# A change to a kernel

A Trainium2 kernel in raw Bass. Each change is traced through the code before it is run; then its result is given, and at the end why.

## The inputs

From the reference program:

~~~python
kernel_name = 'mk_gnn_ffn_d1_gnn_r8_ab3d14'
~~~

The reference program's inputs, by name, type and shape:

~~~text
x: float32 [12500, 256]
src: int32 [212500]
dst: int32 [212500]
L0_gnn_W: float32 [256, 256]
L0_gnn_att_src: float32 [4, 64]
L0_gnn_att_dst: float32 [4, 64]
L0_gnn_bias: float32 [256]
L0_gnn_ln_gamma: float32 [256]
L0_gnn_ln_beta: float32 [256]
L0_ffn_Wr: float32 [256, 8]
L0_ffn_br: float32 [8]
L0_ffn_W1: float32 [8, 256, 512]
L0_ffn_b1: float32 [8, 512]
L0_ffn_W2: float32 [8, 512, 256]
L0_ffn_b2: float32 [8, 256]
L0_ffn_gamma: float32 [256]
L0_ffn_beta: float32 [256]
~~~

## The kernel

This version passes the check below. Parts that the changes do not touch are left out, as marked.

~~~python
from contextlib import ExitStack
import math
import concourse.bass as bass
from concourse import mybir
F32 = mybir.dt.float32
BF16 = mybir.dt.bfloat16
I16 = mybir.dt.int16
I32 = mybir.dt.int32
U32 = mybir.dt.uint32
ALU = mybir.AluOpType
ACT = mybir.ActivationFunctionType
X = mybir.AxisListType.X
P = 128
TILES = 14
EARLY = 10
ACT_TILES = 4
CHUNK = TILES * P
GATHERS = TILES - 1
# ... lines 19 to 24 stand in the diff
PAIR_RING = 4
TOP16 = (1 << 15) - 1
NEG_SLOPE, LN_EPS, DEN_EPS = 0.2, 1e-5, 1e-16
ROOT_SEED = 1597463007.0
BIG = 1e30
CAPACITY_FACTOR = 1.25
GROUP = 512
def sure_rounds(chunks):
    return ((chunks | RING - 1) - 3) // RING
def sizes(N, E):
    chunks = -(-E // CHUNK)
    sure = sure_rounds(chunks)
    steps = chunks + N // P + 1
    steps = max(0, -(-(steps - 3 - sure * RING) // (RING * WALK))) * RING * WALK + sure * RING + 3
    blocks = -(-(N + P) // (2 * P)) * 2
    groups = -(-N // GROUP)
    return chunks, steps, blocks, groups
class At:
    def __init__(self, k, mul, off):
        self.k, self.mul, self.off = k, mul, off
    def number(self, lead=0):
        return self.k * self.mul + (self.off + lead)
    def slot(self, lead=0, ring=None):
        return (self.off + lead) % (ring or self.mul)
    def landed(self, dmas, lead=0, ring=None):
        ring = ring or self.mul
        return self.k * (16 * dmas * (self.mul // ring)) + 16 * dmas * ((self.off + lead) // ring + 1)
class Ticks:
    def __init__(self, sem, names, back):
        self.sem, self.names, self.back, self.at = sem, names.split(), back, 0
        assert len(set(self.names)) == len(self.names)
    def mark(self, name, ins):
        assert self.names[self.at % len(self.names)] == name, (name, self.names[self.at % len(self.names)])
        self.at += 1
        ins.then_inc(self.sem, 1)
    def value(self, name, at, lead=0):
        n = len(self.names)
        return at.k * (n * at.mul) + ((at.off + lead + self.back) * n + self.names.index(name) + 1)
    def wait(self, eng, name, at, lead=0):
        eng.wait_ge(self.sem, self.value(name, at, lead))
    def skip(self, eng, names, at):
        i = self.names.index(names[0])
        assert self.names[i:i + len(names)] == list(names) and self.at % len(self.names) == i
        eng.wait_ge(self.sem, self.value(names[0], at) - 1)
        eng.sem_inc(self.sem, len(names))
        self.at += len(names)
    def credit(self, eng, ahead=(), rounds=0):
        full = self.back - (rounds or bool(ahead))
        self.at = self.names.index(ahead[0]) if ahead else 0
        eng.sem_inc(self.sem, len(self.names) * full + self.at)
    def rest(self, eng, ahead, then=None):
        n, a = self.names.index(then[0]) if then else len(self.names), self.at
        assert self.names[a - len(ahead):a] == list(ahead)
        if a < n:
            eng.wait_ge(self.sem, len(self.names) * (self.back - 1) + a)
            eng.sem_inc(self.sem, n - a)
        self.at = n if then else 0
def build(nc, x, src_t, dst, W, att_src, att_dst, g_bias, g_gamma, g_beta, Wr, br, W1, b1, W2, b2,
          f_gamma, f_beta, out, N, E):
    D = x.shape[1]
    H, C = att_src.shape
    NE, _, F = W1.shape
    KD, KF = D // P, F // P
    chunks, STEPS, BLOCKS, GROUPS = sizes(N, E)
    SURE = sure_rounds(chunks)
    HC1 = H * (C + 1)
    ONE, AS, AD = HC1, HC1 + 1, HC1 + 1 + H
    TW = AD + H
    R5 = 1 + H
    SR = R5 * TILES
    SHIFT, HAS = HC1, HC1 + H
    AW = HAS + 1
    SCHED = 256
    assert N + 2 * P <= TOP16
    assert STEPS + 8 <= SCHED and SR <= P and D == H * C
    QB = GROUP // P
    PAIRS = BLOCKS // 2
    PAIR = 2 * P
    LOADED = PAIRS // PAIR_RING * PAIR_RING + 3
    SCHED_AT = (3 * PAIR_RING, 9 * PAIR_RING, 11 * PAIR_RING)
    assert PAIRS >= 12 * PAIR_RING and LOADED * 2 <= BLOCKS + ROWS_RING - 1
    QL = -(-(N - (GROUPS - 1) * GROUP) // P)
    XO_ROWS = (GROUPS + 1) * GROUP
    with ExitStack() as ctx:
        def sb(name, shape, dt=F32):
            return ctx.enter_context(nc.sbuf_tensor(name, shape, dt))
        def sem(name):
            return ctx.enter_context(nc.semaphore(name))
        bank = [ctx.enter_context(nc.psum_tensor(f"bank{i}", [P, 512], F32)) for i in range(8)]
        table = nc.dram_tensor("table", [BLOCKS * P, TW], F32, kind="Internal").ap()
        dst16 = nc.dram_tensor("dst16", [chunks * CHUNK], I16, kind="Internal").ap()
        x_src = nc.dram_tensor("x_src", [chunks * P, D], F32, kind="Internal").ap()
        x_mid = nc.dram_tensor("x_mid", [XO_ROWS, D], F32, kind="Internal").ap()
# ... lines 118 to 122 left out
        zeros = sb("zeros", [P, D])
        g_aff = sb("g_aff", [P, 3, D])
        f_aff = sb("f_aff", [P, 2, D])
# ... lines 126 to 138 left out
        step_tab = sb("step_tab", [1, 2, SCHED], I32)
        w_tab = sb("w_tab", [P, SCHED])
        tot_i = sb("tot_i", [1, 2], I32)
        turn = sb("turn", [1, 5])
        idx = [sb(f"idx{i}", [P, TILES], I32) for i in range(RING)]
        dst_s = sb("dst_s", [SR, 2, P], I16)
        dst_b = sb("dst_b", [P, 2, CHUNK], I16)
        tab_w = sb("tab_w", [P, RING, TW])
        x_w = sb("x_w", [P, RING, D])
# ... lines 148 to 152 left out
        rows = sb("rows", [P, RING, TILES, TW])
# ... lines 154 to 159 left out
        sel = sb("sel", [P, RING])
        mask = sb("mask", [P, RING])
        newseg = sb("newseg", [SR, 2, P + 1])
# ... lines 163 to 173 left out
        adsh = sb("adsh", [P, RING, 2 * H])
# ... lines 175 to 180 left out
        acc = sb("acc", [P, AW])
        carry = sb("carry", [1, AW])
# ... lines 183 to 190 left out
        mpen = sb("mpen", [P, RING])
# ... lines 192 to 197 left out
        x_o = sb("x_o", [P, 2, D + 2])
# ... lines 199 to 215 left out
        flat_rows = rows[:, :, :, :].rearrange("p a t c -> p (a t c)")
        flat_oh = oh[:, :, :, :].rearrange("p a t n -> p (a t n)")
        def part(flat, at, *shape):
            names = "abcd"[:len(shape)]
            assert at + math.prod(shape) <= flat.shape[1]
# ... lines 221 to 224 left out
        row_out = part(flat_msg, n_in, PAIR_RING, 2, TW)
# ... lines 226 to 229 left out
        assert 2 * TILES * HC1 - 2 * QB * D >= max(TILES * HC1, 2 * KF * GROUP)
        slot_size, n_w = TILES * TW, 2 * KD * F
        EP = chunks * TILES
        wide = flat_rows[:, 0:EP].bitcast(I32)
        x_idx = flat_oh[:, 0:chunks * TILES].bitcast(I32)
# ... lines 235 to 240 stand in the diff
        w2_sb = part(flat_rows, slot_size + n_w, 2, KF, D)
        fo = part(flat_rows, slot_size + 2 * n_w, 2, QB, D)
        fxT = part(flat_rows, 3 * slot_size, 2, KD, GROUP)
        assert 3 * QB * D <= slot_size and slot_size + 2 * n_w + 2 * QB * D <= 3 * slot_size
        s_w = sem("s_w")
# ... lines 246 to 249 left out
        s_pad = sem("s_pad")
        s_sched = sem("s_sched")
        s_wide = sem("s_wide")
        s_narrow = sem("s_narrow")
        s_dst16 = sem("s_dst16")
        s_idx = [sem(f"s_idx{i}") for i in range(RING)]
        s_dst = [sem(f"s_dst{i}") for i in range(2)]
        s_rows = [sem(f"s_rows{i}") for i in range(RING)]
        s_win = [sem(f"s_win{i}") for i in range(RING)]
# ... lines 259 to 265 stand in the diff
        s_fw1 = [[sem(f"s_fw1_{i}_{half}") for half in range(2)] for i in range(2)]
        s_fb1 = sem("s_fb1")
        s_fw2 = sem("s_fw2")
        s_fx = [sem(f"s_fx{i}") for i in range(3)]
        s_stored = sem("s_stored")
        s_const = sem("s_const")
        s_pool = sem("s_pool")
# ... lines 273 to 275 left out
        s_nested = sem("s_nested")
        s_granted = sem("s_granted")
        s_dve_held = sem("s_dve_held")
        s_sp_held = sem("s_sp_held")
# ... lines 280 to 284 left out
        dve2 = Ticks(sem("dve2"), """
            EDGE_V self_z ZE self_l LE SEL* D MASK* DMIN self_d LAST_HI* LAST_R* LAST_MID* MPEN* LAST_LO* st_m msg0 mv_m msg1 msg2 msg3 r_t msg4
            wcur^ r_sc newseg^ r_mn node^ r_d1 r_d pen^ NODE_V* RUNMAX^ NOHAS* LASTMAX^ MTILE* ohT0^ MNODE* AD* MAXSELF* ohT^ ZN*
# ... lines 288 to 290 left out
        act2 = Ticks(sem("act2"), """oh_b* we we_act carry msgs0 asrc^ msgs rexp acc carried oh* xrow xT wself selfm ln2 y2 lhs ln1 y1 xln xrstd""", 6)
        pe2 = Ticks(sem("pe2"), "nodemax* agg lT^ xrow xT lastT^ turned^ expand* carry half router", 6)
        fin = At(0, 1, 0)
# ... lines 294 to 329 left out
        pads = [(r, min(P, XO_ROWS - r)) for r in range(N, XO_ROWS, P)]
        block = ctx.enter_context(nc.Block())
        def row(v):
            return v.rearrange("(a d) -> a d", a=1)
        def head_cols(ap):
            return ap.rearrange("p (h c) -> p h c", h=H)
        def over(ap, n):
            return ap.unsqueeze(len(ap.shape)).to_broadcast([*ap.shape, n])
        def hold(eng, counted):
            eng.sem_inc(counted, 1)
        def four(k, step):
            for j in range(RING):
                step(At(k, RING, j + 1), -2, 5)
        def far_rounds(eng, total, step, long=False):
            with eng.If(total > SURE * RING + 3):
                with eng.Fori(SURE, (STEPS - 3) // RING, WALK) as far:
                    with eng.If(far * RING + 3 < total):
                        with nc.Fori(far, far + WALK, engines=[eng.engine], hint_back_edge=long) as k:
                            with eng.If(k * RING + 3 < total):
                                four(k, step)
                        hold(eng, s_nested)
        def walk(eng, total, step, long=False):
            for j in range(-4, 1):
                step(At(0, RING, j), -j, 5)
            with nc.Fori(0, SURE, engines=[eng.engine], hint_back_edge=long) as k:
                four(k, step)
            hold(eng, s_nested)
            far_rounds(eng, total, step, long)
        def among(lo, hi):
            return [lo <= lag <= hi for lag in (-2, -1, 0, 1, 2, 3, 4, 5)]
        def behind(total):
            return [At(total // RING, RING, j) for j in (1, 2, 3)]
# ... lines 362 to 377 stand in the diff
            eng.wait_ge(s_setup, N_SETUP)
            return eng.value_load(tot_i[0:1, 0:1], min_val=SURE * RING + 3, max_val=STEPS)
        @block.sync
        def _(sp):
            sp.dma_start(wx[:, :, 0:D], W.rearrange("(k p) n -> p k n", p=P)).then_inc(s_w, 16)
            def load_pair(at, lead):
                sp.dma_start(x_in[:, at.slot(lead), :, :],
                             x[bass.ds(at.number(lead) * PAIR, PAIR), :].rearrange("(p b) d -> p b d", b=2))\
                  .then_inc(s_x[at.slot(lead)], 16)
            for b in range(3):
                load_pair(At(0, PAIR_RING, 0), b)
            sp.wait_ge(s_setup, 1)
            sp.dma_start(first[:, 0:chunks],
                         dst[0:chunks * CHUNK].rearrange("(a c e) -> a c e", a=1, e=CHUNK)[:, :, 0],
                         allow_slow_non_contiguous=True).then_inc(s_sched, 16)
            for i, v in enumerate((g_bias, g_gamma, g_beta)):
# ... lines 394 to 401 stand in the diff
                sp.dma_start(table[bass.ds(at.number(lead) * PAIR, PAIR), :].rearrange("(p b) c -> p b c", b=2),
                             row_out[:, at.slot(lead), :, :]).then_inc(s_tab[at.slot(lead)], 16)
            def store_x(i):
                landed = sum(p.stop - p.start for p in x_parts[i % x_ring:i + 1:x_ring])
                sp.wait_ge(s_xrow[i % x_ring], 16 * landed)
                hold(sp, s_sp_held)
                sp.dma_start(*x_rows_out(x_parts[i])).then_inc(s_xsrc[i % x_ring], 16)
            def pair(at, more, stores=True):
                if more:
                    p1_pe.wait(sp, "T*", at, -2)
                    hold(sp, s_sp_held)
                    p1_dve.wait(sp, "stats*", at, -2)
                    hold(sp, s_sp_held)
                    load_pair(at, 3)
# ... lines 416 to 422 stand in the diff
                    pair(at, True)
            def load_edges(at):
                slot = at.slot(1)
                c = sp.value_load(step_tab[0:1, 1, bass.ds(at.number(5), 1)], min_val=0, max_val=chunks - 1)
                sp.dma_start(idx[slot][:, :], src_t[bass.ds(c * P, P), :]).then_inc(s_idx[slot], 16)
            def load_dst(slot, c):
                sp.dma_start(dst_s[:, slot, :], dst16.rearrange("(t o e) -> t o e", o=1, e=P)
                             [bass.ds(c * TILES, TILES), :, :].to_broadcast([TILES, R5, P])).then_inc(s_dst[slot], 16)
                sp.dma_start(dst_b[:, slot, :], dst16.rearrange("(a e) -> a e", e=CHUNK)
                             [bass.ds(c, 1), :].to_broadcast([P, CHUNK])).then_inc(s_dst[slot], 16)
            def load_window(at, lead):
                slot = at.slot(lead)
                w = sp.value_load(step_tab[0:1, 0, bass.ds(at.number(lead), 1)], min_val=0, max_val=N)
                sp.dma_start(tab_w[:, slot, :], table[bass.ds(w, P), :]).then_inc(s_win[slot], 16)
                sp.dma_start(x_w[:, slot, :], x[bass.ds(w, P), :]).then_inc(s_win[slot], 16)
            def load_x(slot, c):
                sp.dma_start(xe[:, slot, :], x_src[bass.ds(c * P, P), :]).then_inc(s_xe[slot], 16)
            def step(at, lo, hi):
                before, prev, own, ahead, far, to_row, to_turn, to_load = among(lo, hi)
                if to_load:
                    dve2.wait(sp, "xstat", at, -1)
                    hold(sp, s_sp_held)
                    pe2.wait(sp, "xT", at, -1)
                    hold(sp, s_sp_held)
                    load_x(at.slot(5, 2), sp.value_load(step_tab[0:1, 1, bass.ds(at.number(5), 1)],
                                                        min_val=0, max_val=chunks - 1))
                if ahead:
                    sp.wait_ge(s_rows[at.slot(1)], rows_landed(at, 1))
                    hold(sp, s_sp_held)
                    load_edges(at)
                if far:
                    dve2.wait(sp, "ohT^", at)
                    hold(sp, s_sp_held)
                    load_dst(at.slot(0, 2), sp.value_load(step_tab[0:1, 1, bass.ds(at.number(4), 1)],
                                                          min_val=0, max_val=chunks - 1))
                if prev:
                    sp.wait_ge(s_mid, at.k * (16 * RING) + 16 * (at.off + 1))
                    hold(sp, s_sp_held)
                if prev:
                    dve2.wait(sp, "xmid", at)
                    hold(sp, s_sp_held)
                    w = sp.value_load(step_tab[0:1, 0, bass.ds(at.number(-1), 1)], min_val=0, max_val=N)
                    sp.dma_start(x_mid[bass.ds(w, P), :], x_o[:, at.slot(-1, 2), 0:D]).then_inc(s_mid, 16)
                    if ahead:
                        load_window(at, 3)
            sp.sem_inc(s_mid, 32)
            for at in each_pair(0, PAIR_RING):
                pair(at, True, at.off > 0)
            pairs(PAIR_RING, 2 * PAIR_RING)
            sp.dma_start(wide, dst[0:P * EP].rearrange("(p e) -> p e", p=P)).then_inc(s_wide, 16)
            pairs(2 * PAIR_RING, SCHED_AT[1])
            sp.wait_ge(s_narrow, 1)
            hold(sp, s_sp_held)
            sp.dma_start(dst16[0:P * EP].rearrange("(p e) -> p e", p=P), narrow).then_inc(s_dst16, 16)
            pairs(SCHED_AT[1], PAIRS // PAIR_RING * PAIR_RING)
            total = steps_to_run(sp)
            for j in range(RING):
                c = sp.value_load(step_tab[0:1, 1, j:j + 1], min_val=0, max_val=chunks - 1)
                sp.dma_start(idx[j][:, :], src_t[bass.ds(c * P, P), :]).then_inc(s_idx[j], 16)
            for at in each_pair(PAIRS // PAIR_RING * PAIR_RING, PAIRS):
                pair(at, False)
            store_pair(each_pair(PAIRS - 1, PAIRS)[0], 0)
            sp.wait_ge(s_dst16, 16)
            hold(sp, s_sp_held)
            for j in range(2):
                load_dst(j, sp.value_load(step_tab[0:1, 1, j:j + 1], min_val=0, max_val=chunks - 1))
# ... lines 489 to 505 stand in the diff
                sp.dma_start(fx[:, at.slot(lead), :, :],
                             x_mid[bass.ds(at.number(lead) * GROUP, GROUP), :].rearrange("(q p) d -> p q d", p=P))\
                  .then_inc(s_fx[at.slot(lead)], 16)
            dve2.wait(sp, MSGS[-1], last, -2)
            hold(sp, s_sp_held)
            act2.wait(sp, "msgs", last, -2)
            hold(sp, s_sp_held)
            load_group(At(0, 3, 0), 0)
            load_group(At(0, 3, 0), 1)
            step(last, -2, 0)
            step(over_last, -2, -1)
            for slot in range(RING):
                for sem_, n in ((s_idx, (total + (RING - 1 + RING - 1 - slot)) // RING * 16),
                                (s_win, (total + (1 + RING - 1 - slot)) // RING * 32)):
                    sp.wait_ge(sem_[slot], n)
                    hold(sp, s_sp_held)
            for slot in range(2):
                sp.wait_ge(s_dst[slot], (total + (1 + 2 - slot)) // 2 * 32)
                hold(sp, s_sp_held)
                sp.wait_ge(s_xe[slot], (total + (RING - slot)) // 2 * 16)
                hold(sp, s_sp_held)
            sp.wait_ge(s_setup, N_PICKED)
            picked = [sp.value_load(top_ii[0:1, i:i + 1], min_val=0, max_val=NE - 1) for i in range(2)]
            for i, e in enumerate(picked):
# ... lines 530 to 535 left out
            for i, e in enumerate(picked):
                sp.dma_start(w2_sb[:, i, :, :],
                             W2[bass.ds(e, 1), :, :].rearrange("o (k p) f -> p (o k) f", p=P)).then_inc(s_fw2, 16)
                sp.dma_start(b2_sb[:, i, :], b2[bass.ds(e, 1), :].to_broadcast([P, D])).then_inc(s_fw2, 16)
            sp.wait_ge(s_mid, (total + 2) * 16)
            hold(sp, s_sp_held)
            sp3.credit(sp)
            with sp.Fori(0, (GROUPS - 1) // 6) as k:
                for j in range(6):
                    at3, at2 = At(k * 2, 3, j), At(k * 3, 2, j)
                    dve3.wait(sp, "out", at2, -1)
                    hold(sp, s_sp_held)
                    load_group(at3, 2)
                    dve3.wait(sp, "out", at2)
                    hold(sp, s_sp_held)
                    sp.dma_start(out[bass.ds(at2.number() * GROUP, GROUP), :].rearrange("(q p) d -> p q d", p=P),
                                 fo[:, at2.slot(), :, :]).then_inc(s_stored, 16)
                    sp.wait_ge(s_stored, at2.k * 32 + 16 * (j + 1))
                    hold(sp, s_sp_held)
                    sp3.skip(sp, ["stored"], at2)
            last = At(0, 2, GROUPS - 1)
            dve3.wait(sp, "out", last)
            hold(sp, s_sp_held)
            tail = [(r, min(P, N - r)) for r in range((GROUPS - 1) * GROUP, N, P)]
            for q, (r, n) in enumerate(tail):
# ... lines 561 to 564 left out
        @block.gpsimd
        def _(pool):
            pool.iota(iota_col[:, :], [[0, 1]], base=0, channel_multiplier=1,
                      allow_small_or_imprecise_dtypes=True).then_inc(s_const, 1)
            pool.memset(ones[:, :], 1.0).then_inc(s_const, 1)
            pool.memset(eps[:, :], LN_EPS).then_inc(s_const, 1)
            pool.memset(zeros[:, :], 0.0).then_inc(s_const, 1)
            pool.memset(ident[:, :], 0.0).then_inc(s_const, 1)
# ... lines 573 to 602 stand in the diff
                pool.wait_ge(s_tab[j], 16 * (len(range(j, PAIRS, PAIR_RING)) + 1))
            pool.wait_ge(s_dst16, 16)
            def gather(at, lo, hi, repeated=False, cell=0):
# ... lines 606 to 613 stand in the diff
                if not first_row:
                    act2.wait(pool, "msgs", at, -3)
                    hold(pool, s_granted)
                    dve2.wait(pool, MSGS[-1], at, -3)
                    hold(pool, s_granted)
                if repeated and cell == 0:
                    pool.wait_ge(s_turn, at.k * (2 * RING) + 2 * (at.off - SURE * RING))
                    hold(pool, s_granted)
                if not first_row:
                    pe2.wait(pool, "expand*", at, -3)
                if repeated:
                    pool.tensor_tensor(turn[:, cell:cell + 1], turn[:, 2:3], turn[:, 2:3], ALU.add).then_inc(s_turn, 1)
                for t in range(GATHERS):
                    if t == FIRST_ROW:
                        if not first_row:
                            pe2.wait(pool, "lT^", at, -2)
                        if repeated:
                            pool.tensor_tensor(turn[:, cell + 1:cell + 2], turn[:, 2:3], turn[:, 2:3], ALU.add).then_inc(s_turn, 1)
                    pool.indirect_dma_start(rows[:, slot, t, :], None, table,
                                            bass.IndirectOffsetOnAxis(ap=idx[slot][:, t:t + 1], axis=0),
                                            bounds_check=None, oob_is_err=False).then_inc(s_rows[slot], 16)
            for n in range(-4, SURE * RING + 1):
                gather(At(0, RING, n), -n if n < 1 else -2, 5)
            pool.sem_inc(s_turn, 2)
            far_rounds(pool, total, lambda at, lo, hi: gather(at, lo, hi, repeated=True))
            gather(behind(total)[0], -2, 1, repeated=True, cell=3)
        @block.tensor
        def _(pe):
            pe.wait_ge(s_const, 6)
            pe.wait_ge(s_w, 16)
            for k in range(KD):
                pe.matmul(psW[:, 0:D], ones[:, :], wx[:, k, 0:D], start=(k == 0), stop=(k == KD - 1))
            p1_pe.credit(pe, ahead=["T*"])
            def transpose_pair(at, lead):
                pe.wait_ge(s_x[at.slot(lead)], at.landed(1, lead))
                p1_dve.wait(pe, "xT*", at, lead - 3)
                for b in range(2):
                    for k in range(KD):
                        mm = pe.transpose(psX[(at.off + lead) % 2][:, b, k, :],
                                          x_in[:, at.slot(lead), b, k * P:(k + 1) * P], ident[:, :])
                p1_pe.mark("T*", mm)
            transpose_pair(At(0, PAIR_RING, 0), 0)
# ... lines 656 to 661 left out
            def pair(at, more):
# ... lines 663 to 667 left out
                for b in range(2):
                    p1_act.wait(pe, ("lg0", "lg1")[b], at, -2)
                    for k in range(KD):
                        mm = pe.matmul(psH[at.off % 2 * 2 + b], xT[:, at.off % 2, b, k, :], wx[:, k, :],
                                       start=(k == 0), stop=(k == KD - 1))
                    p1_pe.mark(("R0", "R1")[b], mm)
            def pairs(begin, end):
                with pe.Fori(begin // PAIR_RING, end // PAIR_RING) as k:
                    for j in range(PAIR_RING):
                        pair(At(k, PAIR_RING, j), True)
            pairs(0, SCHED_AT[0])
# ... lines 679 to 681 left out
            pairs(SCHED_AT[0], SCHED_AT[1])
# ... lines 683 to 688 left out
            pairs(SCHED_AT[1], PAIRS // PAIR_RING * PAIR_RING)
            for at in each_pair(PAIRS // PAIR_RING * PAIR_RING, PAIRS):
                pair(at, at.number() < PAIRS - 1)
            p1_act.wait(pe, "lg1", each_pair(PAIRS - 1, PAIRS)[0])
            pe.matmul(bank[7][0:1, 0:D], zeros[:, 0:1], zeros[:, :], start=True, stop=False, skip_group_check=True)
            pe.matmul(bank[7][0:1, D:D + 1], zeros[:, 0:1], zeros[:, 0:1], start=False, stop=False,
                      skip_group_check=True)
            pe.matmul(psC[:, 0:D], zeros[:, 0:1], zeros[:, :], start=True, stop=True)
            pe.matmul(psC[:, D:], zeros[:, 0:1], zeros[:, 0:AW - D], start=True, stop=True)
            pe2.credit(pe, rounds=4)
            total = steps_to_run(pe)
            def step(at, lo, hi):
                s, q = at.slot(0, 2), at.slot(-1, 2)
                before, prev, own, ahead, far, to_row, to_turn, to_load = among(lo, hi)
# ... lines 703 to 740 left out
                if to_turn:
                    pe.wait_ge(s_xe[at.slot(4, 2)], at.landed(1, 4, 2))
                    dve2.wait(pe, MSGS[-1], at)
                    act2.wait(pe, "carry", at)
# ... lines 745 to 769 left out
                if prev:
                    dve2.wait(pe, "merged3", at)
                    act2.wait(pe, "carry", at)
# ... lines 773 to 776 left out
                if own:
                    act2.wait(pe, "acc", at)
# ... lines 779 to 781 left out
                if prev:
                    act2.wait(pe, "lhs", at)
                    dve2.wait(pe, "mv_m", at)
                    pe2.mark("router", pe.matmul(psZ, m_lhs[:, s:s + 1], x_o[:, s, 0:D + 1], start=False, stop=False,
# ... lines 786 to 788 left out
            walk(pe, total, step)
            ahead_of_last, last, over_last = behind(total)
            step(ahead_of_last, -2, 1)
            step(last, -2, 0)
            step(over_last, -2, -1)
# ... lines 794 to 850 left out
            pe.matmul(psZ, m_lhs[:, 0:1], x_o[:, 0, 0:D + 1], start=False, stop=False, skip_group_check=True)
# ... lines 852 to 857 left out
            pe.wait_ge(s_fwr, 64)
# ... lines 859 to 861 left out
            transpose_rows(At(0, 2, 0), 0)
            pe3.rest(pe, ["xT"])
            pe.wait_ge(s_setup, N_TOP)
            pe.matmul(bank[5][:, 0:2], ones[0:1, :], rt[0:1, WTOP, 0:2], start=True, stop=True).then_inc(s_once, 1)
            pe.wait_ge(s_setup, N_TOP + 1)
            with pe.Fori(0, (GROUPS - 1) // 2) as k:
                for j in range(2):
                    group(At(k, 2, j))
# ... lines 870 to 878 stand in the diff
            for j in range(PAIR_RING):
                act.sem_inc(s_tab[j], 16)
            act.wait_ge(s_pool, 7)
            def pair_rstd(at, lead):
                s = at.slot(lead)
                p1_dve.wait(act, "mv*", at, lead - 1)
                p1_act.mark("ln*", act.activation(y1[:, s, :, 0], mv1[:, s, :, 1], ACT.Ln, bias=eps[:, 0:1]))
                p1_act.wait(act, "ln*", at, lead - 1)
                p1_act.mark("rstd*", act.activation(y1[:, s, :, 1], y1[:, s, :, 0], ACT.Exp, scale=-0.5))
            def pair(at, more):
# ... lines 889 to 891 left out
                for b in range(2):
                    ps, y = psH[at.off % 2 * 2 + b], y1[:, s, b, 1:2]
                    p1_pe.wait(act, ("R0", "R1")[b], at)
                    p1_act.mark(("row0", "row1")[b],
                                act.activation(head_cols(row_out[:, s, b, 0:HC1])[:, :, 0:C], head_cols(ps[:, 0:D]),
                                               ACT.Copy, scale=y))
                    p1_act.mark(("lg0", "lg1")[b],
                                act.activation(row_out[:, s, b, AS:TW], ps[:, D:D + 2 * H], ACT.Copy, scale=y))
                if more:
                    pair_rstd(at, 1)
            pair_rstd(At(0, PAIR_RING, 0), 0)
            p1_act.rest(act, ["ln*", "rstd*"])
            with act.Fori(0, PAIRS // PAIR_RING) as k:
                for j in range(PAIR_RING):
# ... lines 906 to 915 stand in the diff
                before, prev, own, ahead, far, to_row, to_turn, to_load = among(lo, hi)
                def copy_one_hots(to):
                    half = TILES // 2
                    for i in range(2):
                        ins = act.activation(to[:, i * half:(i + 1) * half, :],
                                             psO[i].rearrange("p (t n) -> p t n", n=P), ACT.Copy)
                    return ins
                def messages(tiles, name):
                    for t in tiles:
                        for h in range(H):
                            ins = act.activation(head_cols(msg[:, s, t, :])[:, h, :],
                                                 head_cols(rows[:, at.slot(), t, 0:HC1])[:, h, :], ACT.Copy,
# ... lines 928 to 942 left out
                if before:
                    pe2.wait(act, "carry", at, -1)
                    act2.mark("carry", act.activation(carry[:, :], psC, ACT.Copy))
                else:
                    act2.skip(act, ["carry"], at)
# ... lines 948 to 952 left out
                if far:
# ... lines 954 to 956 left out
                    act2.mark("asrc^", act.activation(asrc[:, :].rearrange("p (t r) -> p t r", r=R5),
                                                      rows[:, at.slot(2), :, ONE:AD], ACT.Copy))
# ... lines 959 to 964 left out
                if prev:
# ... lines 966 to 969 left out
                    pe2.wait(act, "carry", at, -1)
                    act2.mark("acc", act.activation(acc[:, 0:HC1], psA, ACT.Copy))
                    act2.wait(act, "rexp", at)
                    act2.wait(act, "carry", at)
                    for h in range(H):
                        ins = act.activation(head_cols(r_c[:, :])[:, h, :], head_cols(carry[:, 0:HC1])[:, h, :],
                                             ACT.Copy, scale=r_f[:, h:h + 1])
                    act2.mark("carried", ins)
                else:
                    act2.skip(act, ["rexp", "acc", "carried"], at)
# ... lines 980 to 984 left out
                if to_row:
                    row13 = rows[:, at.slot(3), GATHERS, :]
# ... lines 987 to 1011 left out
                if prev:
                    dve2.wait(act, "mv_m", at)
                    act2.mark("ln2", act.activation(ln2[:, 2:3], x_o[:, s, D + 1:D + 2], ACT.Ln, bias=eps[:, 0:1]))
# ... lines 1015 to 1018 left out
                    act2.mark("lhs", act.activation(m_lhs[:, s:s + 1], mask[:, at.slot(-2):at.slot(-2) + 1], ACT.Copy,
# ... lines 1020 to 1033 left out
            walk(act, total, step)
            ahead_of_last, last, over_last = behind(total)
            step(ahead_of_last, -2, 1)
            step(last, -2, 0)
            step(over_last, -2, -1)
            fin_dve.wait(act, "mv_m", fin)
            fin_act.mark("ln2", act.activation(ln2[:, 2:3], x_o[:, 0, D + 1:D + 2], ACT.Ln, bias=eps[:, 0:1]))
# ... lines 1041 to 1044 left out
            fin_act.mark("lhs", act.activation(m_lhs[:, 0:1], mask[:, 2:3], ACT.Copy, scale=ln2[:, 3:4]))
# ... lines 1046 to 1058 left out
            with act.Fori(0, (GROUPS - 1) // 2) as k:
                for j in range(2):
                    group(At(k, 2, j), GROUP)
            group(At(0, 2, GROUPS - 1), QL * P)
        @block.vector
        def _(dve):
# ... lines 1065 to 1069 left out
            def prepare(at, lead):
# ... lines 1071 to 1073 left out
                p1_dve.mark("xT*", dve.tensor_copy(xT[:, (at.off + lead) % 2, :, :, :], psX[(at.off + lead) % 2]))
# ... lines 1075 to 1080 left out
                hold(dve, s_dve_held)
                for b in range(2):
                    ins = dve.bn_aggr(mv1[:, s, b, :], st1[:, s, b, :])
                p1_dve.mark("mv*", ins)
            def prepare_next(p):
# ... lines 1086 to 1091 stand in the diff
                                   att[:, :, :].unsqueeze(1).to_broadcast([P, KD, 2, D]), ALU.mult))
            link(dve.tensor_reduce(wx[:, :, D:], w_att[:, :, :, :].rearrange("p k i (h c) -> p k (i h) c", h=H), X, ALU.add))
            assert done[0] == N_ATT
            prepare(At(0, PAIR_RING, 0), 0)
            p1_dve.rest(dve, ["xT*", "stats*", "mv*"])
            dve.wait_ge(s_once, 1)
            link(dve.scalar_tensor_tensor(out=wx[:, :, :], in0=psW.unsqueeze(1).to_broadcast([P, KD, D + 2 * H]),
                                          scalar=-1.0 / D, in1=wx[:, :, :], op0=ALU.mult, op1=ALU.add))
            assert done[0] == N_WX
# ... lines 1101 to 1112 left out
            link(dve.tensor_tensor_scan(lows[:, 1, 1:256], lows[:, 0, 0:255], zeros[0:1, 0:255], 0.0, ALU.add, ALU.add))
            prepare_next(6)
            link(dve.scalar_tensor_tensor(out=lows[:, 2, :], in0=lows[:, 1, :], scalar=-float(P), in1=first[:, 0:256],
                                          op0=ALU.mult, op1=ALU.add))
            prepare_next(7)
            link(dve.tensor_scalar(tot_i[:, 0:1], lows[:, 1, chunks:chunks + 1], 0.0, None, ALU.add))
            prepare_next(8)
            link(dve.tensor_scalar(tot_i[:, 0:1], tot_i[:, 0:1], RING - 1, None, ALU.bitwise_or))
            assert done[0] == N_LOWS
            for p in range(9, SCHED_AT[0] + 1):
# ... lines 1123 to 1125 left out
            for half in range(2):
                col, p = s_col[:, half, :], SCHED_AT[0] + 1 + half * 9
                link(dve.tensor_scalar(col[:, 0:1], iota_col[:, :], float(half * P), None, ALU.add))
                prepare_next(p)
                link(dve.tensor_scalar(s_cmp[:, 0:chunks], s_both[:, 0, 0:chunks], col[:, 0:1], None, ALU.is_le))
                prepare_next(p + 1)
                link(dve.tensor_reduce(col[:, 1:2], s_cmp[:, 0:chunks], X, ALU.add))
# ... lines 1133 to 1135 left out
                link(dve.tensor_scalar(s_cmp[:, 0:chunks + 1], s_both[:, 0, 0:chunks + 1], col[:, 0:1], 1e9,
                                       ALU.is_gt, ALU.mult))
                prepare_next(p + 4)
                link(dve.tensor_tensor(s_cmp[:, 0:chunks + 1], s_cmp[:, 0:chunks + 1],
                                       s_both[:, 1, 0:chunks + 1], ALU.add))
                prepare_next(p + 5)
                link(dve.tensor_reduce(col[:, 2:3], s_cmp[:, 0:chunks + 1], X, ALU.min))
                prepare_next(p + 6)
                link(dve.scalar_tensor_tensor(out=col[:, 3:4], in0=col[:, 0:1], scalar=float(P), in1=col[:, 2:3],
                                              op0=ALU.mult, op1=ALU.add))
                prepare_next(p + 7)
                link(dve.tensor_scalar(s_out[:, 0, half:half + 1], col[:, 3:4], float(N), None, ALU.min))
                prepare_next(p + 8)
            for i in range(2):
                for half in range(2):
# ... lines 1151 to 1156 stand in the diff
            link(dve.tensor_copy(step_tab[:, :, :], psS[0:1, :].rearrange("p (a s) -> p a s", a=2)))
            prepare_next(SCHED_AT[1] + 2)
            link(dve.tensor_copy(w_tab[:, :], psS[:, 0:SCHED]))
            prepare_next(SCHED_AT[1] + 3)
            assert done[0] == N_SETUP
            with dve.Fori(SCHED_AT[1] // PAIR_RING + 1, PAIRS // PAIR_RING) as k:
                for j in range(PAIR_RING):
                    prepare(At(k, PAIR_RING, j), 1)
            for p in range(PAIRS // PAIR_RING * PAIR_RING, PAIRS - 1):
                prepare_next(p)
            dve.wait_ge(s_aff, 48)
            total = steps_to_run(dve)
            link(dve.tensor_copy(ident_b[:, :], ident[:, :]))
            dve2.credit(dve, rounds=4)
            def step(at, lo, hi, beside=None):
                s, q = at.slot(0, 2), at.slot(-1, 2)
                s4, q4, n4 = at.slot(), at.slot(-1), at.slot(1)
                before, prev, own, ahead, far, to_row, to_turn, to_load = among(lo, hi)
# ... lines 1175 to 1194 left out
                def message(name):
                    t = 2 * MSGS.index(name)
                    mark(own, name, lambda: dve.tensor_tensor(
                        msg[:, s, t:t + 2, :].rearrange("p t (h c) -> p t h c", h=H),
                        rows[:, s4, t:t + 2, 0:HC1].rearrange("p t (h c) -> p t h c", h=H),
# ... lines 1200 to 1204 left out
                def row_variance():
                    done("xstat")
                    hold(dve, s_dve_held)
                    act2.wait(dve, "xln", at, -1)
                    hold(dve, s_dve_held)
                    mark(to_turn, "xvar", lambda: dve.bn_aggr(xmv[:, :], xst[:, :]))
                if lo > 2:
# ... lines 1212 to 1227 left out
                mark(own, "ZE", lambda: dve.tensor_tensor(ze[:, :, :], rows[:, s4, :, AS:AD], edge_v[:, :, 0:H], ALU.add))
# ... lines 1229 to 1234 left out
                pe2.wait(dve, "carry", at, -2)
# ... lines 1236 to 1239 left out
                mark(own, "D", lambda: dve.tensor_tensor(le[:, :, :], ze[:, :, :], edge_v[:, :, H:], ALU.subtract))
                act2.wait(dve, "lhs", at, -1)
                mark(ahead, "MASK*", lambda: dve.tensor_tensor(
                    mask[:, n4:n4 + 1], node[:, q:q + 1], wcur[:, q, 1:2], ALU.is_lt))
# ... lines 1244 to 1268 left out
                if prev:
                    act2.wait(dve, "carry", at)
# ... lines 1271 to 1321 left out
                if prev:
                    act2.wait(dve, "acc", at)
# ... lines 1324 to 1370 left out
                if prev:
                    dve.wait_ge(s_mid, at.k * (16 * RING) + 16 * at.off)
# ... lines 1373 to 1527 left out
def kernel(**inputs):
# ... lines 1529 to 1531 left out
    N, E = inputs["x"].shape[0], inputs["src"].shape[0]
    chunks, _, blocks, _ = sizes(N, E)
    padded = chunks * CHUNK
    host = {k: _np.ascontiguousarray(v) for k, v in inputs.items()}
    rows = _np.zeros(((blocks + ROWS_RING - 1) * P, host["x"].shape[1]), host["x"].dtype)
# ... lines 1537 to 1556 left out
~~~

## The check

Each version is built for the chip and then run in the instruction-level simulator with its race detector on. The run must end, and the outputs must be finite and agree with the reference within bounds. A version can fail by a data race, a semaphore race, a deadlock, NaN or inf, wrong values, a read of memory that it has not written, or a refusal by the build. The simulator fills memory that was never written with NaN and refuses most reads of bytes that still belong to an earlier tile.

## Change 1, to the kernel above

~~~diff
--- before.py
+++ after.py
@@ -19,6 +19,8 @@
 X_BATCH = 3
 X_LAG = 5
 X_SLOT = GATHERS // X_BATCH * X_BATCH
+X_FIRST = 9
+X_AHEAD = 8
 WALK = 5
 RING = 4
 ROWS_RING = 4
@@ -235,6 +237,9 @@
         assert 2 * EP <= GATHERS * TW
         x_parts = [slice(i, min(i + X_BATCH, chunks)) for i in range(0, chunks, X_BATCH)]
         x_ring = X_SLOT * (RING - 1) // X_BATCH
+        slot_parts = X_SLOT // X_BATCH
+        late_parts = range(len(x_parts) - 2 * slot_parts, len(x_parts))
+        x_turn = -len(x_parts) % x_ring
         narrow = flat_rows[:, EP:2 * EP].bitcast(I16)[:, 0:EP]
         fx = part(flat_rows, 0, 3, QB, D)
         w1_sb = part(flat_rows, slot_size, 2, KD, F)
@@ -259,7 +264,7 @@
         s_xidx = sem("s_xidx")
         s_xrow = [sem(f"s_xrow{i}") for i in range(x_ring)]
         s_xsrc = [sem(f"s_xsrc{i}") for i in range(x_ring)]
-        s_xdone = sem("s_xdone")
+        s_xrest = sem("s_xrest")
         s_xe = [sem(f"s_xe{i}") for i in range(2)]
         s_mid = sem("s_mid")
         s_fwr = sem("s_fwr")
@@ -362,16 +367,23 @@
         def each_pair(begin, end):
             return [At(p // PAIR_RING, PAIR_RING, p % PAIR_RING) for p in range(begin, end)]
         def pair_ahead(c):
-            return (c - 2) * PAIRS // chunks
+            return (c - X_AHEAD) * PAIRS // chunks
         def stage(c):
-            c %= x_ring * X_BATCH
+            c = (c + x_turn * X_BATCH) % (x_ring * X_BATCH)
             return (c // X_SLOT + 1) * slot_size + c % X_SLOT * D
+        def parts_of(slot):
+            return [len(x_parts) - x_ring + (slot - 1) * slot_parts + j for j in range(slot_parts)]
         def x_rows_out(part):
             return (x_src.rearrange("(q i) d -> q (i d)", i=chunks)[:, part.start * D:part.stop * D],
                     flat_rows[:, bass.ds(stage(part.start), (part.stop - part.start) * D)])
-        def stored_x(eng):
-            eng.wait_ge(s_xdone, 1)
-            hold(eng, s_nested)
+        def x_taken(eng):
+            for i in range(len(x_parts) - x_ring, len(x_parts)):
+                eng.wait_ge(s_xrow[i % x_ring], 16 * sum(p.stop - p.start for p in x_parts[i % x_ring::x_ring]))
+                hold(eng, s_nested)
+        def x_left(eng, parts):
+            for i in parts:
+                eng.wait_ge(s_xsrc[i % x_ring], 16 * (i // x_ring + 1))
+                hold(eng, s_nested)
         def rows_landed(at, lead):
             return at.landed(GATHERS, lead)
         def steps_to_run(eng):
@@ -394,8 +406,6 @@
                 sp.dma_start(g_aff[:, i, :], row(v).to_broadcast([P, D])).then_inc(s_aff, 16)
             sp.dma_start(wr_sb[:, :, :], Wr.rearrange("(k p) e -> p k e", p=P)).then_inc(s_fwr, 16)
             sp.dma_start(rt[:, 0, :], row(br)).then_inc(s_fwr, 16)
-            for i, v in enumerate((f_gamma, f_beta)):
-                sp.dma_start(f_aff[:, i, :], row(v).to_broadcast([P, D])).then_inc(s_fwr, 16)
             def store_pair(at, lead):
                 p1_act.wait(sp, "lg1", at, lead)
                 hold(sp, s_sp_held)
@@ -416,7 +426,7 @@
                 if stores:
                     store_pair(at, -1)
                 for i, p in enumerate(x_parts):
-                    if pair_ahead(p.stop - 1) + X_LAG == at.number():
+                    if i not in late_parts and pair_ahead(p.stop - 1) + X_LAG == max(at.number(), 0):
                         store_x(i)
             def pairs(begin, end):
                 for at in each_pair(begin, end):
@@ -489,17 +499,22 @@
             for j in range(PAIR_RING):
                 sp.wait_ge(s_tab[j], 16 * (len(range(j, PAIRS, PAIR_RING)) + 1))
                 sp.wait_ge(s_x[j], 16 * len(range(j, LOADED, PAIR_RING)))
-            sp.wait_ge(s_pad, 16 * len(pads))
             for j in range(RING):
                 load_window(At(0, RING, 0), j)
-            for i, p in enumerate(x_parts):
-                if pair_ahead(p.stop - 1) + X_LAG >= PAIRS:
-                    store_x(i)
-            for j in range(x_ring):
-                sp.wait_ge(s_xsrc[j], 16 * len(x_parts[j::x_ring]))
-            sp.sem_inc(s_xdone, 1)
+            x_left(sp, [0])
             load_x(0, sp.value_load(step_tab[0:1, 1, 0:1], min_val=0, max_val=chunks - 1))
-            walk(sp, total, step)
+            for i in late_parts:
+                store_x(i)
+            for i, v in enumerate((f_gamma, f_beta)):
+                sp.dma_start(f_aff[:, i, :], row(v).to_broadcast([P, D])).then_inc(s_fwr, 16)
+            for r, n in pads:
+                sp.dma_start(x_mid[r:r + n, :], zeros[0:n, :]).then_inc(s_pad, 16)
+            def loop_step(at, lo, hi):
+                if lo == 1:
+                    x_left(sp, range(len(x_parts) - x_ring, len(x_parts)))
+                    sp.wait_ge(s_pad, 16 * len(pads))
+                step(at, lo, hi)
+            walk(sp, total, loop_step)
             ahead_of_last, last, over_last = behind(total)
             step(ahead_of_last, -2, 0)
             def load_group(at, lead):
@@ -573,30 +588,22 @@
             pool.wait_ge(s_const, 5)
             pool.affine_select(out=ident[:, :], in_=ident[:, :], compare_op=ALU.not_equal, fill=1.0, base=0,
                                pattern=[[-1, P]], channel_multiplier=1).then_inc(s_const, 1)
-            pool.memset(row_out[:, :, :, :], 1.0).then_inc(s_pool, 1)
-            pool.memset(newseg[:, :, :], 1.0).then_inc(s_pool, 1)
-            pool.memset(acc[:, :], 1.0).then_inc(s_pool, 1)
-            pool.memset(carry[:, :], 0.0).then_inc(s_pool, 1)
-            pool.memset(mask[:, :], 0.0).then_inc(s_pool, 1)
-            pool.memset(x_o[:, :, :], 0.0).then_inc(s_pool, 1)
             pool.memset(turn[:, :], 0.0)
-            pool.memset(rows[:, :, GATHERS, :], 1.0).then_inc(s_pool, 1)
             def gather_x(c):
                 i, r = divmod(c, X_BATCH)
                 if r == 0 and i >= x_ring:
                     pool.wait_ge(s_xsrc[i % x_ring], 16 * (i // x_ring))
                     hold(pool, s_granted)
-                if c > 1:
+                if c >= X_AHEAD:
                     p1_pe.wait(pool, "T*", each_pair(pair_ahead(c), PAIRS)[0])
                 pool.indirect_dma_start(flat_rows[:, bass.ds(stage(c), D)], None, x,
                                         bass.IndirectOffsetOnAxis(ap=x_idx[:, c * TILES + GATHERS:(c + 1) * TILES], axis=0),
                                         bounds_check=None, oob_is_err=False).then_inc(s_xrow[i % x_ring], 16)
             pool.wait_ge(s_xidx, 16)
-            for c in range(chunks // 3):
+            for c in range(X_FIRST):
                 gather_x(c)
-            pool.wait_ge(s_wide, 16)
-            pool.tensor_scalar(narrow, wide, float(TOP16), None, ALU.min).then_inc(s_narrow, 1)
-            for c in range(chunks // 3, chunks):
+            pool.wait_ge(s_xrest, 16)
+            for c in range(X_FIRST, chunks):
                 gather_x(c)
             total = steps_to_run(pool)
             for j in range(PAIR_RING):
@@ -606,8 +613,8 @@
                 slot = at.slot(1)
                 if not among(lo, hi)[3]:
                     return
-                if at.off + 1 == 1:
-                    stored_x(pool)
+                if 1 <= at.off + 1 < RING:
+                    x_left(pool, parts_of(at.off + 1))
                 pool.wait_ge(s_idx[slot], at.landed(1, 1))
                 hold(pool, s_granted)
                 first_row = lo == 1
@@ -870,9 +877,11 @@
             last_group(At(0, 2, GROUPS - 1))
         @block.scalar
         def _(act):
+            x_lists = src_t[0:chunks * P, :].rearrange("(q i) t -> q (i t)", i=chunks)
+            act.dma_start(x_idx[:, 0:X_FIRST * TILES], x_lists[:, 0:X_FIRST * TILES]).then_inc(s_xidx, 16)
             for i, v in enumerate((att_src, att_dst)):
                 act.dma_start(att[:, i, :], v.rearrange("(a h) c -> a (h c)", a=1).to_broadcast([P, D])).then_inc(s_att, 16)
-            act.dma_start(x_idx, src_t[0:chunks * P, :].rearrange("(q i) t -> q (i t)", i=chunks)).then_inc(s_xidx, 16)
+            act.dma_start(x_idx[:, X_FIRST * TILES:], x_lists[:, X_FIRST * TILES:]).then_inc(s_xrest, 16)
             act.preload_act_table_set("natural_log_exp_and_others")
             p1_act.credit(act, ahead=["ln*", "rstd*"])
             act.wait_ge(s_const, 6)
@@ -906,10 +915,8 @@
                     pair(At(k, PAIR_RING, j), True)
             for at in each_pair(PAIRS // PAIR_RING * PAIR_RING, PAIRS):
                 pair(at, at.number() < PAIRS - 1)
-            for r, n in pads:
-                act.dma_start(x_mid[r:r + n, :], zeros[0:n, :]).then_inc(s_pad, 16)
             act2.credit(act, rounds=4)
-            stored_x(act)
+            x_taken(act)
             total = steps_to_run(act)
             def step(at, lo, hi):
                 s, q = at.slot(0, 2), at.slot(-1, 2)
@@ -1086,6 +1093,13 @@
                 prepare(At(p // PAIR_RING, PAIR_RING, p % PAIR_RING), 1)
             p1_dve.credit(dve, ahead=["xT*", "stats*", "mv*"])
             link(dve.memset(first[:, :], N))
+            dve.memset(row_out[:, :, :, :], 1.0).then_inc(s_pool, 1)
+            dve.memset(newseg[:, :, :], 1.0).then_inc(s_pool, 1)
+            dve.memset(acc[:, :], 1.0).then_inc(s_pool, 1)
+            dve.memset(carry[:, :], 0.0).then_inc(s_pool, 1)
+            dve.memset(mask[:, :], 0.0).then_inc(s_pool, 1)
+            dve.memset(x_o[:, :, :], 0.0).then_inc(s_pool, 1)
+            dve.memset(rows[:, :, GATHERS, :], 1.0).then_inc(s_pool, 1)
             dve.wait_ge(s_w, 16)
             dve.wait_ge(s_att, 32)
             link(dve.tensor_tensor(w_att[:, :, :, :], wx[:, :, 0:D].unsqueeze(2).to_broadcast([P, KD, 2, D]),
@@ -1151,6 +1165,8 @@
                     link(dve.tensor_scalar(s_diag[:, i, half, :], ident[:, :], s_out[:, i, half:half + 1], None, ALU.mult))
                     prepare_next(SCHED_AT[0] + 19 + 2 * i + half)
             assert done[0] == N_DIAG
+            dve.wait_ge(s_wide, 16)
+            dve.tensor_scalar(narrow, wide, float(TOP16), None, ALU.min).then_inc(s_narrow, 1)
             for p in range(SCHED_AT[0] + 23, SCHED_AT[1] + 2):
                 prepare_next(p)
             dve.wait_ge(s_once, 3)
~~~

### Trace

1. The diff, in order.
- Constants X_FIRST = 9 and X_AHEAD = 8.
- slot_parts, late_parts and x_turn are added.
- s_xdone goes and s_xrest arrives.
- pair_ahead and stage are recomputed. stage addresses the x staging in rows slots 1 to 3.
- stored_x is replaced by x_taken (s_xrow) and x_left (s_xsrc).
- On sync, the f_aff loads and the pads move after load_x(0). Late stores of x_src move after load_x(0). The full s_xsrc wait before load_x(0) becomes x_left(sp, [0]). loop_step adds waits at lo == 1.
- On gpsimd, seven memsets and the narrow computation leave, and the gather split is at 9 with s_xrest.
- gather() waits per slot by parts_of.
- On scalar, the index list loads in two pieces, the pads leave and x_taken replaces stored_x.
- On vector, the seven memsets and narrow arrive.

2. Staging geometry. GATHERS = 13, so X_SLOT = 12, slot_parts = 4 and x_ring = 12*3//3 = 12. With x_turn = -len(x_parts) % 12, part len-12 has turned index 0 mod 12 and lands at the start of slot 1, part len-8 in slot 2 and part len-4 in slot 3. parts_of(1) is len-12..len-9, parts_of(2) is len-8..len-5 and parts_of(3) is len-4..len-1. Each gather into slot 1, 2 or 3 waits for exactly the stores that last read it. Turned indices keep the period 12, so the reuse wait on s_xsrc[i % 12] >= 16*(i//12) still names the previous user. This closes.

3. Index list. Columns 0 to 9*14-1 signal s_xidx, the rest s_xrest. gather_x(8) reads up to column 125, inside the first piece. gather_x(9) follows the wait on s_xrest. Each semaphore has one DMA, so 16 means landed.

4. Does moving the memsets to vector stall scalar? act.wait_ge(s_pool, 7) needs seven increments. They come after `link(dve.memset(first[:, :], N))` and before the waits on s_w and s_att, with nothing from scalar among the printed lines ahead of them. The rows memset covers row 13 of each slot. The staging ends at 12*D of a slot, and 13*TW exceeds that because TW > D. wide and narrow end at 2*EP <= 13*TW. No overlap. Whether unprinted vector lines order later same-engine reads of these buffers is not shown.

5. Does narrow on vector form a cycle? sync issues the wide load before its pair 8. Vector waits s_wide after the N_DIAG work, near pair 34, and sync waits s_narrow after its pair 35. Sync's pair 35 needs stats* of pair 33, which vector has prepared by then. No cycle. The operands are SBUF, I32 in and I16 out, as before on gpsimd.

6. Late parts and the gathers. Late parts are the last 8. A gather of part i waits for the store of part i-12, at most len-13, which is not late and is issued in the pair loop. Scalar's x_taken waits only for gathers, so it does not need the late stores. No deadlock here.

7. Pads. Their DMAs write x_mid rows from N on. loop_step waits s_pad at lo == 1, which is j = -1. The first x_mid store needs prev, lag -1 >= lo, and so happens only in the loop after j = 0. The pads are ordered before it. zeros is written long before, by the gpsimd memset counted in s_const. Closed.

8. Is x_left(sp, [0]) enough for load_x(0)? The store is `x_src.rearrange("(q i) d -> q (i d)", i=chunks)[:, part.start * D:part.stop * D]`. Part 0 writes rows q*chunks + 0, 1, 2 for every q. It does not write rows 0 to 383. The load is `x_src[bass.ds(c * P, P), :]`, rows c*128 to c*128+127 in a run.

9. Real numbers. Let chunks be 60 as an illustration: 20 parts, part 19 being i = 57..59. Rows 0..127 for c = 0 are q = 0 with i = 0..59, q = 1 with i = 0..59, and q = 2 with i = 0..7. So load_x(0) reads rows of all 20 parts. Any chunks up to 128 gives the same. For larger counts a 128-row run still spans about 42 parts. The list `src_t[0:chunks * P, :].rearrange("(q i) t -> q (i t)", i=chunks)` has the same layout, so x_src row r matches src_t row r and the load is meant to want all i.

10. What orders these? In the before code the loop `sp.wait_ge(s_xsrc[j], 16 * len(x_parts[j::x_ring]))` over all 12 covered every part. After the change only s_xsrc[0] >= 16 is waited. The gpsimd reuse waits cover parts up to len-13 and reach sync through s_xrow. Parts len-12..len-9, 8..11 in the example, are issued in the pair loop with no wait on their s_xsrc before load_x(0), apart from part 0 where it is among them. The Trainium skill's DMA page says two DMAs through the same engine or queue are not ordered, and that a dependent one must wait for the completion semaphore. The load reads rows such as 24..35 of `x_src`, which stores 8..11 write.

11. The late parts are worse placed: `for i in late_parts: store_x(i)` stands after load_x(0). Rows 36..59 (q = 0, i = 36..59) are unwritten when the load is issued, and the stores that follow it do not wait for s_xe. That is both a read of unwritten bytes and an unordered write after the read.

12. Does loop_step repair later loads? walk starts at j = -4 with lo = 4, hi = 5, where to_load is true and load_x fetches number 1. j = -3 and j = -2 fetch numbers 2 and 3. The wait for the last 12 parts comes only at lo == 1, j = -1. Up to three more loads therefore read x_src without it.

13. Weighing. The riskiest change is load_x(0) on x_src. Its conflict with the late stores exists on every schedule. The unwritten rows are met by the same DMA and might be reported as such or as NaN. The forecast is a data race on x_src in DRAM, with an unwritten read as the near alternative.

Verdict before the run: it fails with a data race (chance of passing: 4 in 100).

### Result

The version produced NaN or inf.

~~~text
NonfiniteError: x_src has 5888 nan elements, 17.96875%
~~~

## Trying a fix

Steps 8 to 12 found this. The 5888 NaN elements, 17.96875% of 32768, are 23 of 128 rows at D = 256, matching eight late parts whose last holds two chunks. All parts must be stored and landed before `load_x(0)`, which also covers the three loads that follow.

~~~diff
--- before.py
+++ after.py
@@ -502,8 +502,8 @@
             for j in range(RING):
                 load_window(At(0, RING, 0), j)
-            x_left(sp, [0])
-            load_x(0, sp.value_load(step_tab[0:1, 1, 0:1], min_val=0, max_val=chunks - 1))
             for i in late_parts:
                 store_x(i)
+            x_left(sp, range(len(x_parts) - x_ring, len(x_parts)))
+            load_x(0, sp.value_load(step_tab[0:1, 1, 0:1], min_val=0, max_val=chunks - 1))
             for i, v in enumerate((f_gamma, f_beta)):
                 sp.dma_start(f_aff[:, i, :], row(v).to_broadcast([P, D])).then_inc(s_fwr, 16)
~~~

The last twelve parts cover every residue of `s_xsrc`, and each wait asks for that semaphore's full count, so every row of `x_src` has landed before any load. The late stores need only gathers that do not depend on `load_x(0)`, so no cycle appears. The second wait in `loop_step` is then already met. The remaining risk is a fault so far hidden, such as an ordering that the vector memsets or the moved `narrow` lost among unprinted lines. Chance of passing: 80 in 100.

The patched version failed with a data race.

~~~text
RaceCondition: Single-core race (core 0)
READ(turn) without proper synchronization with prior op WRITE(turn) which is Pool instruction #12, but this READ is only synchronized with Pool instructions through #11.
Prior Instruction I-2614 :  PL Memset out=[dt.float32@turn_set:[[5, 1], [1, 5]]] mode=Const constant=0 
Current Instruction I-9065 :  PL TensorTensor wait:S[pe2]>=R[Pool_tmp_9062] out=[dt.float32@turn_set+3:[[5, 1], [1, 1]]] in=[dt.float32@turn_set+2:[[5, 1], [1, 1]], dt.float32@turn_set+2:[[5, 1], [1, 1]]] op=AluOpType.add  update:S[s_turn]++1
~~~

### A second try, on top of the first

The NaN is gone; the first patch cured its fault, and a second one that it hid now shows. `pool.memset(turn[:, :], 0.0)`, Pool #12, has no increment. Before the change the `rows` memset followed it on Pool and incremented `s_pool`; scalar waited for 7, so that wait covered `turn` as well. Change 1 moved all seven counted memsets to vector, so no compute instruction with an increment follows the `turn` memset before `turn` is read. The later read, `turn[:, 2:3]` with output at `turn_set+3`, is `gather(behind(total)[0], -2, 1, repeated=True, cell=3)`. It is ordered only through #11, likely the `affine_select`, whose increment is the sixth on `s_const`; tensor and scalar wait for six. The memset lacks a counted Pool compute successor before that read. Placing it before `affine_select` supplies that and changes no count.

~~~diff
--- before.py
+++ after.py
@@ -587,7 +587,7 @@
             pool.memset(ident[:, :], 0.0).then_inc(s_const, 1)
             pool.wait_ge(s_const, 5)
+            pool.memset(turn[:, :], 0.0)
             pool.affine_select(out=ident[:, :], in_=ident[:, :], compare_op=ALU.not_equal, fill=1.0, base=0,
                                pattern=[[-1, P]], channel_multiplier=1).then_inc(s_const, 1)
-            pool.memset(turn[:, :], 0.0)
             def gather_x(c):
                 i, r = divmod(c, X_BATCH)
~~~

The `affine_select` now follows the memset in Pool's queue, and its increment makes `s_const` reach 6. The engines that wait for 6 pass that order back to Pool through `pe2`, which the failing read waits on. No semaphore total changes, and `turn` shares nothing with `ident`. The other moved instructions carry increments. What remains is a fault that shows only after this read, in the last gathers or in the expert part, and that seems unlikely. Chance of passing: 86 in 100.

The patched version passed the check.

The run confirms both orders together, though not on a chip. The first patch was run alone and failed on `turn`; the second was not run alone. The patch cures both faults. It gives up issuing the late stores after `load_x(0, ...)`; the `f_aff` loads and pads stay deferred. The second cause omits that `narrow`, with `.then_inc(s_narrow, 1)`, also left Pool and had covered `turn`. An increment on the `turn` memset with scalar's wait raised to 8 is another possible place; it was not run, and any wait on `s_pool` in the left-out lines would have to be checked for the new total.

## Why change 1 failed

Read-after-write order decides the first fault. The Trainium skill's DMA page says that only the completion semaphore orders a DMA that reads what an earlier DMA wrote. Before the change, late stores stood ahead of the load, and full counts on all twelve `s_xsrc` semaphores were waited for.

A chip would be harmed: it issues the load before the late stores and can read stale rows (not run).

The second rule comes from the code and the race message. A Pool compute instruction without an increment is covered by a later counted Pool compute instruction whose count reaches the reader, directly or through other engines, or by an explicit drain on Pool. The increments of the x gathers, which are DMAs issued after the memset and waited for by scalar in `x_taken`, did not cover it. Pool's own program order was not accepted as synchronization for `turn`.

The trace in hindsight. Step 13 went wrong. It called the unwritten rows something that "might be reported as such or as NaN" and put the race first. Step 11 already had the stronger fact: `for i in late_parts:` stands after `load_x(0, ...)` on the same issuing engine. The check's text says memory never written is filled with NaN, and `x_src` is an `Internal` DRAM tensor with no other printed writer. The assumption left untested was that the race would be reported before the values the load read.

Step 10 also drew the reach of the reuse waits too wide. The reuse waits for the stores of parts len-20..len-13 belong to the gathers of the late parts. By the printed waits those reach sync only in the late `store_x` calls, which stand after `load_x(0, ...)`. At the load, the reuse waits that had reached sync covered parts only up to len-21.

The first two of the three early loads of step 12 are real gaps by the code, though no message reports them. The patched version does not have them, since its full wait precedes `load_x(0, ...)`.

Step 4 followed the seven memsets to vector but did not ask what their leaving took from Pool. The uncounted `pool.memset(turn[:, :], 0.0)` stayed behind, and the second run showed that gap.

To carry over. When stores are deferred past a load of the same DRAM tensor, map the load's rows through the store's rearranged layout. If a needed row's only store is issued after the load on the same queue, expect unwritten data (NaN here) ahead of a race report. When counted instructions move to another engine, check which uncounted ones they leave without cover.
